# Split of the input loads on the sync queue and later scheduling of the weight preparation across the five engines

A Trainium2 kernel in raw Bass, reviewed for correctness before it was run.

## The reference

~~~python
import numpy as np
import jax
import jax.numpy as jnp
def _softmax(x, axis=-1):
    return jax.nn.softmax(x, axis=axis)
def _gelu(x):
    return jax.nn.gelu(x, approximate=True)
def _silu(x):
    return jax.nn.silu(x)
def _sigmoid(x):
    return jax.nn.sigmoid(x)
def _layernorm(x, axis=-1, eps=1e-05):
    m = jnp.mean(x, axis=axis, keepdims=True)
    v = jnp.var(x, axis=axis, keepdims=True)
    return (x - m) / jnp.sqrt(v + eps)
def _scatter_add(tgt, idx, src, axis=0):
    return tgt.at[idx].add(src)
def _segment_sum(src, seg, n):
    return jax.ops.segment_sum(src, seg, n)
kernel_name = 'mk_adj_resnorm_d2_adj_r2_bb3e44'
def setup_inputs(seed: int=0):
    np.random.seed(seed)
    _w = jnp.asarray
    def _rec_inputs():
        import jax
        import jax.numpy as jnp
        _gk = jax.random.key(seed)
        x = -0.0002928 + 1 * jax.random.normal(jax.random.fold_in(_gk, 1), (64, 128, 128), jnp.float32)
        _a = jax.random.bernoulli(jax.random.fold_in(_gk, 2), 0.03125, (64, 128, 128))
        _a = jnp.logical_or(_a, jnp.swapaxes(_a, -1, -2))
        _a = jnp.logical_or(_a, jnp.eye(128, dtype=bool))
        adj = _a.astype(jnp.int32)
        _nm = jnp.ones((64, 128), dtype=bool)
        nodemask = jnp.where(_nm, 1.0, 0.0).astype(jnp.float32)
        return (x, adj, nodemask)
    x, adj, nodemask = _rec_inputs()
    def _L0_gnn_setup():
        import jax, jax.numpy as jnp
        import numpy as np
        LEAKY_SLOPE = 0.2
        NEG_INF = -9000000000000000.0
        def _edge_scores(h, a_k):
            e = jnp.einsum('bid,bjd->bij', h * a_k[:, 0], h)
            return jax.nn.leaky_relu(e, negative_slope=LEAKY_SLOPE)
        key = jax.random.key(seed)
        k1, k2, k3, k4, k5, k6 = jax.random.split(key, 6)
        B, N, D = (32, 256, 128)
        hidden = jax.random.normal(k1, (B, N, D), dtype=jnp.float32)
        adj = jax.random.randint(k2, (B, N, N), 0, 5, dtype=jnp.int32)
        a_0 = jax.random.normal(k3, (D, 1), dtype=jnp.float32)
        a_1 = jax.random.normal(k4, (D, 1), dtype=jnp.float32)
        a_2 = jax.random.normal(k5, (D, 1), dtype=jnp.float32)
        a_3 = jax.random.normal(k6, (D, 1), dtype=jnp.float32)
        return {'hidden': hidden, 'adj': adj, 'a_0': a_0, 'a_1': a_1, 'a_2': a_2, 'a_3': a_3}
    _L0_gnn_all = _L0_gnn_setup()
    _L0_gnn_in = {k: v for k, v in _L0_gnn_all.items() if k in ('a_0', 'a_1', 'a_2', 'a_3')}
    del _L0_gnn_all
    def _L1_gnn_setup():
        import jax, jax.numpy as jnp
        import numpy as np
        D_MODEL = 128
        NUM_REL = 40
        def _direction(x, W, Wg, b, bg, adj, rel_ids):
            h = x @ W.T
            g = h @ Wg.T
            vals = (h[:, :, None, :] + b) * jax.nn.sigmoid(g[:, :, None, :] + bg)
            onehot = (adj[..., None] == rel_ids).astype(h.dtype)
            return jnp.einsum('bnmr,bmrd->bnd', onehot, vals)
        key = jax.random.key(seed)
        ks = jax.random.split(key, 16)
        B, N, d = (2, 256, D_MODEL)
        s = 0.02
        inp = {'node': jax.random.normal(ks[0], (B, N, d), dtype=jnp.float32), 'node_mask': jnp.ones((B, N), dtype=jnp.float32), 'adj_mat': jax.random.randint(ks[1], (B, N, N), 0, 41, dtype=jnp.int32), 'W_fwd': jax.random.normal(ks[2], (d, d), dtype=jnp.float32) * s, 'W_bwd': jax.random.normal(ks[3], (d, d), dtype=jnp.float32) * s, 'W_loop': jax.random.normal(ks[4], (d, d), dtype=jnp.float32) * s, 'Wg_fwd': jax.random.normal(ks[5], (d, d), dtype=jnp.float32) * s, 'Wg_bwd': jax.random.normal(ks[6], (d, d), dtype=jnp.float32) * s, 'Wg_loop': jax.random.normal(ks[7], (d, d), dtype=jnp.float32) * s, 'b_fwd': jax.random.normal(ks[8], (NUM_REL - 1, d), dtype=jnp.float32) * s, 'b_bwd': jax.random.normal(ks[9], (NUM_REL - 1, d), dtype=jnp.float32) * s, 'b_loop': jax.random.normal(ks[10], (1, d), dtype=jnp.float32) * s, 'bg_fwd': jax.random.normal(ks[11], (NUM_REL - 1, d), dtype=jnp.float32) * s, 'bg_bwd': jax.random.normal(ks[12], (NUM_REL - 1, d), dtype=jnp.float32) * s, 'bg_loop': jax.random.normal(ks[13], (1, d), dtype=jnp.float32) * s}
        return inp
    _L1_gnn_all = _L1_gnn_setup()
    _L1_gnn_in = {k: v for k, v in _L1_gnn_all.items() if k in ('W_fwd', 'W_bwd', 'W_loop', 'Wg_fwd', 'Wg_bwd', 'Wg_loop', 'b_fwd', 'b_bwd', 'b_loop', 'bg_fwd', 'bg_bwd', 'bg_loop')}
    del _L1_gnn_all
    return {'x': x, 'adj': adj, 'nodemask': nodemask, 'L0_gnn_a_0': _L0_gnn_in['a_0'], 'L0_gnn_a_1': _L0_gnn_in['a_1'], 'L0_gnn_a_2': _L0_gnn_in['a_2'], 'L0_gnn_a_3': _L0_gnn_in['a_3'], 'L1_gnn_W_fwd': _L1_gnn_in['W_fwd'], 'L1_gnn_W_bwd': _L1_gnn_in['W_bwd'], 'L1_gnn_W_loop': _L1_gnn_in['W_loop'], 'L1_gnn_Wg_fwd': _L1_gnn_in['Wg_fwd'], 'L1_gnn_Wg_bwd': _L1_gnn_in['Wg_bwd'], 'L1_gnn_Wg_loop': _L1_gnn_in['Wg_loop'], 'L1_gnn_b_fwd': _L1_gnn_in['b_fwd'], 'L1_gnn_b_bwd': _L1_gnn_in['b_bwd'], 'L1_gnn_b_loop': _L1_gnn_in['b_loop'], 'L1_gnn_bg_fwd': _L1_gnn_in['bg_fwd'], 'L1_gnn_bg_bwd': _L1_gnn_in['bg_bwd'], 'L1_gnn_bg_loop': _L1_gnn_in['bg_loop']}
def reference(x, adj, nodemask, L0_gnn_a_0, L0_gnn_a_1, L0_gnn_a_2, L0_gnn_a_3, L1_gnn_W_fwd, L1_gnn_W_bwd, L1_gnn_W_loop, L1_gnn_Wg_fwd, L1_gnn_Wg_bwd, L1_gnn_Wg_loop, L1_gnn_b_fwd, L1_gnn_b_bwd, L1_gnn_b_loop, L1_gnn_bg_fwd, L1_gnn_bg_bwd, L1_gnn_bg_loop):
    import jax
    import jax.numpy as jnp
    def _L0_gnn_ref(hidden, adj, a_0, a_1, a_2, a_3):
        import jax, jax.numpy as jnp
        import numpy as np
        LEAKY_SLOPE = 0.2
        NEG_INF = -9000000000000000.0
        def _edge_scores(h, a_k):
            e = jnp.einsum('bid,bjd->bij', h * a_k[:, 0], h)
            return jax.nn.leaky_relu(e, negative_slope=LEAKY_SLOPE)
        h = hidden
        e_0 = _edge_scores(h, a_0)
        e_1 = _edge_scores(h, a_1)
        e_2 = _edge_scores(h, a_2)
        e_3 = _edge_scores(h, a_3)
        scores = jnp.where(adj == 1, e_0, NEG_INF)
        scores = jnp.where(adj == 2, e_1, scores)
        scores = jnp.where(adj == 3, e_2, scores)
        scores = jnp.where(adj == 4, e_3, scores)
        alpha = jax.nn.softmax(scores, axis=-1)
        return jnp.einsum('bij,bjd->bid', alpha, h)
    def _L1_gnn_ref(node, node_mask, adj_mat, W_fwd, W_bwd, W_loop, Wg_fwd, Wg_bwd, Wg_loop, b_fwd, b_bwd, b_loop, bg_fwd, bg_bwd, bg_loop):
        import jax, jax.numpy as jnp
        import numpy as np
        D_MODEL = 128
        NUM_REL = 40
        def _direction(x, W, Wg, b, bg, adj, rel_ids):
            h = x @ W.T
            g = h @ Wg.T
            vals = (h[:, :, None, :] + b) * jax.nn.sigmoid(g[:, :, None, :] + bg)
            onehot = (adj[..., None] == rel_ids).astype(h.dtype)
            return jnp.einsum('bnmr,bmrd->bnd', onehot, vals)
        rels = jnp.arange(2, NUM_REL + 1, dtype=adj_mat.dtype)
        rel1 = jnp.array([1], dtype=adj_mat.dtype)
        adj_t = jnp.swapaxes(adj_mat, -1, -2)
        out = _direction(node, W_fwd, Wg_fwd, b_fwd, bg_fwd, adj_mat, rels)
        out = out + _direction(node, W_bwd, Wg_bwd, b_bwd, bg_bwd, adj_t, rels)
        out = out + _direction(node, W_loop, Wg_loop, b_loop, bg_loop, adj_t, rel1)
        return jax.nn.relu(out)
    x = _layernorm(x + _L0_gnn_ref(x, adj, L0_gnn_a_0, L0_gnn_a_1, L0_gnn_a_2, L0_gnn_a_3), axis=-1)
    x = _layernorm(x + _L1_gnn_ref(x, nodemask, adj, L1_gnn_W_fwd, L1_gnn_W_bwd, L1_gnn_W_loop, L1_gnn_Wg_fwd, L1_gnn_Wg_bwd, L1_gnn_Wg_loop, L1_gnn_b_fwd, L1_gnn_b_bwd, L1_gnn_b_loop, L1_gnn_bg_fwd, L1_gnn_bg_bwd, L1_gnn_bg_loop), axis=-1)
    return x
_drawn_inputs = setup_inputs
def setup_inputs(seed=0):
    import zlib
    import numpy as np
    out = dict(_drawn_inputs(seed))
    spreads = {}
    factors = {'L1_gnn_Wg_loop': 8.0, 'L1_gnn_bg_loop': 22.462}
    for name, (base, spread) in spreads.items():
        noise = np.random.default_rng([zlib.crc32(name.encode()), seed]).standard_normal(out[name].shape)
        drawn = base * np.exp(spread * noise) if base else spread * noise
        out[name] = jnp.asarray(drawn.astype(out[name].dtype))
    for name, factor in factors.items():
        out[name] = (out[name] * factor).astype(out[name].dtype)
    return out
~~~

## The kernel before

This version passed the check below.

~~~python
from contextlib import ExitStack
import concourse.bass as bass
from concourse import mybir
ALU = mybir.AluOpType
ACT = mybir.ActivationFunctionType
F32 = mybir.dt.float32
BF16 = mybir.dt.bfloat16
I32 = mybir.dt.int32
AX_X = mybir.AxisListType.X
AX_XY = mybir.AxisListType.XY
P = 128
G = 4
W = G * P
SLOPE = 0.2
EPS = 1e-5
PENALTY = 2.0 ** 120
NEG_INF = -9000000000000000.0
KINDS = 4
RELATIONS = 40
LOOP, FWD, BWD = range(3)
FLOAT_MAX = 3.0e38
AHEAD = 5
ORDER = {
    "tensor": "turn_probs:1 products:0 attend:1 turn_y:2 sums:3 gates:2",
    "scalar": "tanhs:3 turned_probs:1 weigh:-1 relu:0 absent:-1 mask:2 turned_y:2 exp:0",
    "vector": "values:3 centre:2 scores:0 residual1:1 stats1:1 residual2:3 stats2:3",
    "gpsimd": "norm1:1 norm2:3",
    "sync": "load:-5 store:5",
}
def program(nc, x, x_t, adj, a_0, a_all, w, wg_t, b_loop, b_fwd, b_bwd, out):
    n_groups = x.shape[0] // G
    x_v = x.rearrange("(k g) n d -> k n g d", g=G)
    x_t_v = x_t.rearrange("(k g) d n -> k d g n", g=G)
    adj_v = adj.rearrange("(k g) n d -> k n g d", g=G)
    out_v = out.rearrange("(k g) n d -> k n g d", g=G)
    with ExitStack() as ctx:
        def sb(name, shape, dt=F32):
            return ctx.enter_context(nc.sbuf_tensor(name, shape, dt))
        def ps(name, shape, dt=F32):
            return ctx.enter_context(nc.psum_tensor(name, shape, dt))
        def sem(name):
            return ctx.enter_context(nc.semaphore(name))
        warm = sb("warm", [P, P])
        ident = sb("ident", [P, P])
        penalties = sb("penalties", [P, P], BF16)
        mean_row = sb("mean_row", [1, P])
        ones_col = sb("ones_col", [P, 1])
        minus_half = sb("minus_half", [P, G])
        a_col = sb("a_col", [P, 1])
        table_loader = sb("table_loader", [P, 1])
        w_rows = sb("w_rows", [P, 3, P])
        w_mid = sb("w_mid", [P, P])
        wg_s = sb("wg_s", [P, 3, P])
        w_both = sb("w_both", [P, 2 * P])
        w_stats = sb("w_stats", [P, 6])
        w_mean = sb("w_mean", [P, 2])
        b_rows = sb("b_rows", [1, 2 * P])
        x_wide = G * (P + 1)
        inputs = sb("inputs", [P, n_groups * (x_wide + 2 * W)])
        xt_at = n_groups * x_wide
        adj_at = n_groups * (x_wide + W)
        x_all = inputs[:, 0:xt_at].rearrange("p (g d) -> p g d", d=P + 1)
        adj_all = inputs[:, adj_at:adj_at + n_groups * W].bitcast(I32)
        def x_s(g):
            return x_all[:, g * G:(g + 1) * G]
        def xt(g):
            return inputs[:, xt_at + g * W:xt_at + (g + 1) * W].rearrange("p (g d) -> p g d", g=G)
        def adj_s(g, n=1):
            return adj_all[:, g * W:(g + n) * W].rearrange("p (g d) -> p g d", d=P)
        mask = sb("mask", [P, 4 * G, P])
        absent = sb("absent", [P, 4 * G, P], BF16)
        n_pairs = n_groups // 2
        sums = sb("sums", [P, 2, n_pairs + 1])
        sum_rows = sb("sum_rows", [P, 1])
        general = sb("general", [1, 1], I32)
        xat = sb("xat", [P, 2, G, P])
        rel4 = sb("rel4", [P, 2, G, P])
        nscore = sb("nscore", [P, 2, G, P])
        nmax = sb("nmax", [P, 2, G])
        prob = sb("prob", [P, 2, G, P])
        rz = sb("rz", [P, 2, G])
        prob_t = sb("prob_t", [P, 2, G, P])
        res1 = sb("res1", [P, 2, G, P])
        st1 = sb("st1", [P, 2, G, 3])
        rs1 = sb("rs1", [P, 2, 2, G])
        y = sb("y", [P, 4, G, P])
        y_t = sb("y_t", [P, 2, G, P])
        th = sb("th", [P, 2, G, P])
        vals = sb("vals", [P, 2, G, P])
        res2 = sb("res2", [P, 2, G, P])
        st2 = sb("st2", [P, 2, G, 3])
        rs2 = sb("rs2", [P, 2, 2, G])
        cent = sb("cent", [P, G, P])
        out_s = sb("out_s", [P, 2, G, P])
        p_e = ps("p_e", [P, G, P])
        p_ut = ps("p_ut", [P, G, P])
        p_o = ps("p_o", [P, 2, 2, 2 * P])
        p_yt = ps("p_yt", [P, G, P])
        p_hg = ps("p_hg", [P, G, 2, P])
        p_ag = ps("p_ag", [P, G, P])
        table_loaded = sem("table_loaded")
        warm_ready = sem("warm_ready")
        warmed = sem("warmed")
        w_loaded = sem("w_loaded")
        a_loaded = sem("a_loaded")
        b_loaded = sem("b_loaded")
        x_loaded = [sem(f"x_loaded{g}") for g in range(n_groups)]
        xt_loaded = [sem(f"xt_loaded{g}") for g in range(n_groups)]
        adj_loaded = [sem(f"adj_loaded{g}") for g in range(n_groups)]
        stored = [sem(f"stored{i}") for i in range(2)]
        const_done = sem("const_done")
        ident_done = sem("ident_done")
        w_step = sem("w_step")
        w_pe = sem("w_pe")
        w_ready = sem("w_ready")
        sum_done = sem("sum_done")
        general_known = sem("general_known")
        mask_done = sem("mask_done")
        absent_done = sem("absent_done")
        xat_done = sem("xat_done")
        e_done = sem("e_done")
        rel4_done = sem("rel4_done")
        score_done = sem("score_done")
        exp_done = sem("exp_done")
        tu_done = sem("tu_done")
        ut_done = sem("ut_done")
        av_done = sem("av_done")
        rz_done = sem("rz_done")
        r1_done = sem("r1_done")
        st1_done = sem("st1_done")
        var1_done = sem("var1_done")
        rstd1_done = sem("rstd1_done")
        y_done = sem("y_done")
        y3_done = sem("y3_done")
        ty_done = sem("ty_done")
        yt_done = sem("yt_done")
        hg_done = [sem(f"hg_done{h}") for h in range(2)]
        tanh_done = [sem(f"tanh_done{h}") for h in range(2)]
        vals_done = [sem(f"vals_done{h}") for h in range(2)]
        ag_done = [sem(f"ag_done{h}") for h in range(2)]
        r2_done = sem("r2_done")
        st2_done = sem("st2_done")
        var2_done = sem("var2_done")
        rstd2_done = sem("rstd2_done")
        cent_done = sem("cent_done")
        out_done = sem("out_done")
        wait_over = {nc.vector: sem("dve_wait_over"), nc.gpsimd: sem("pool_wait_over"),
                     nc.sync: sem("sp_wait_over")}
        n_graphs = x.shape[0]
        n_rel = [1, b_fwd.shape[0], b_bwd.shape[0]]
        g_adj = sb("g_adj", [P, P], I32)
        g_x = sb("g_x", [P, P])
        g_a = sb("g_a", [P, KINDS])
        g_w = sb("g_w", [P, 3, 2, P])
        g_adjf = sb("g_adjf", [P, 2, P])
        g_xt = sb("g_xt", [P, P])
        g_xa = sb("g_xa", [P, KINDS, P])
        g_fifth = sb("g_fifth", [P, KINDS, P])
        g_leaky = sb("g_leaky", [P, KINDS, P])
        g_is = sb("g_is", [P, KINDS, P], I32)
        g_score = sb("g_score", [P, P])
        g_nmax = sb("g_nmax", [P, 1])
        g_prob = sb("g_prob", [P, P])
        g_z = sb("g_z", [P, 1])
        g_rz = sb("g_rz", [P, 1])
        g_prob_t = sb("g_prob_t", [P, P])
        g_res = sb("g_res", [P, P])
        g_stats = sb("g_stats", [P, 6])
        g_mv = sb("g_mv", [P, 2])
        g_var = sb("g_var", [P, 1])
        g_rstd = sb("g_rstd", [P, 1])
        g_y = sb("g_y", [P, P])
        g_y_t = sb("g_y_t", [P, P])
        g_hg = sb("g_hg", [P, 3, 2, P])
        g_rel = sb("g_rel", [P, 1])
        g_bias, at = [], 0
        for n in n_rel:
            g_bias.append(inputs[:, at:at + n * 2 * P].rearrange("p (r d) -> p r d", d=2 * P))
            at += n * 2 * P
        g_sel = sb("g_sel", [P, P])
        g_h = sb("g_h", [P, P])
        g_g = sb("g_g", [P, P])
        g_tanh = sb("g_tanh", [P, P])
        g_vals = sb("g_vals", [P, P])
        g_acc = sb("g_acc", [P, P])
        g_out = sb("g_out", [P, P])
        first_rel = [1, 2, 2]
        terms = sum(n_rel)
        biases = [b_loop, b_fwd, b_bwd]
        g_a_loaded = sem("g_a_loaded")
        g_w_made = sem("g_w_made")
        g_w_ready = sem("g_w_ready")
        g_loaded = sem("g_loaded")
        g_stored = sem("g_stored")
        g_adjf_ready = sem("g_adjf_ready")
        g_turned = sem("g_turned")
        g_xt_ready = sem("g_xt_ready")
        g_xa_ready = sem("g_xa_ready")
        g_e_made = sem("g_e_made")
        g_attn = sem("g_attn")
        g_score_ready = sem("g_score_ready")
        g_prob_ready = sem("g_prob_ready")
        g_prob_turned = sem("g_prob_turned")
        g_prob_t_ready = sem("g_prob_t_ready")
        g_attended = sem("g_attended")
        g_rz_ready = sem("g_rz_ready")
        g_res_ready = sem("g_res_ready")
        g_stats_ready = sem("g_stats_ready")
        g_mv_ready = sem("g_mv_ready")
        g_var_ready = sem("g_var_ready")
        g_rstd_ready = sem("g_rstd_ready")
        g_y_ready = sem("g_y_ready")
        g_y_turned = sem("g_y_turned")
        g_y_t_ready = sem("g_y_t_ready")
        g_hg_made = sem("g_hg_made")
        g_hg_ready = sem("g_hg_ready")
        g_rel_set = sem("g_rel_set")
        g_bias_loaded = sem("g_bias_loaded")
        g_gate_in = sem("g_gate_in")
        g_tanh_ready = sem("g_tanh_ready")
        g_vals_ready = sem("g_vals_ready")
        g_term_made = sem("g_term_made")
        g_term_added = sem("g_term_added")
        g_out_ready = sem("g_out_ready")
        def each_term(eng, b, f, start=None):
            before = 0
            for direction in (LOOP, FWD, BWD):
                if start is not None:
                    start(b, direction)
                with eng.Fori(0, n_rel[direction]) as j:
                    f(b * terms + before + j, direction, j)
                before += n_rel[direction]
        def general_sync(sp):
            sp.wait_ge(general_known, 1)
            found = sp.value_load(general[0:1, 0:1], min_val=0, max_val=1)
            for k in range(2):
                sp.wait_ge(stored[k], 16 * (n_groups // 2 + k))
            with sp.If(found > 0):
                sp.dma_start(g_a[:], a_all).then_inc(g_a_loaded, 16)
                for direction, of in enumerate(biases):
                    sp.dma_start(g_bias[direction], of.rearrange("(a r) d -> a r d", a=1)
                                 .broadcast_to([P, n_rel[direction], 2 * P])).then_inc(g_bias_loaded, 16)
                with sp.Fori(0, n_graphs) as b:
                    sp.dma_start(g_x[:], x[b]).then_inc(g_loaded, 16)
                    sp.dma_start(g_adj[:], adj[b]).then_inc(g_loaded, 16)
                    sp.wait_ge(g_out_ready, b + 1)
                    sp.dma_start(out[b], g_out[:]).then_inc(g_stored, 16)
                    wait_alone(nc.sync, g_stored, 16 * (b + 1))
            sp.nop()
        def general_pool(pool):
            pool.wait_ge(general_known, 1)
            found = pool.value_load(general[0:1, 0:1], min_val=0, max_val=1)
            with pool.If(found > 0):
                with pool.Fori(0, 2 * n_graphs) as n:
                    wait_alone(nc.gpsimd, g_mv_ready, n + 1)
                    nc.gpsimd.tensor_scalar(g_var[:], g_mv[:, 1:2], EPS, None, ALU.add).then_inc(g_var_ready, 1)
                    pool.wait_ge(g_var_ready, n + 1)
                    nc.gpsimd.tensor_tensor(g_rstd[:], g_var[:], minus_half[:, 0:1], ALU.pow)\
                        .then_inc(g_rstd_ready, 1)
            pool.nop()
        def general_scalar(act):
            act.wait_ge(general_known, 1)
            found = act.value_load(general[0:1, 0:1], min_val=0, max_val=1)
            with act.If(found > 0):
                with act.Fori(0, n_graphs) as b:
                    act.wait_ge(g_score_ready, b + 1)
                    nc.scalar.activation(g_prob[:], g_score[:], ACT.Exp, bias=g_nmax[:], accum_out=g_z[:])\
                        .then_inc(g_prob_ready, 1)
                    def tanh_of_gate(n, direction, j):
                        act.wait_ge(g_gate_in, 3 * (n + 1))
                        nc.scalar.activation(g_tanh[:], g_g[:], ACT.Tanh, scale=0.5).then_inc(g_tanh_ready, 1)
                    each_term(act, b, tanh_of_gate)
            act.nop()
        def general_vector(dve):
            dve.wait_ge(general_known, 1)
            found = dve.value_load(general[0:1, 0:1], min_val=0, max_val=1)
            with dve.If(found > 0):
                dve.wait_ge(g_w_made, 6)
                nc.vector.tensor_copy(g_w[:, LOOP], p_hg[:, 0]).then_inc(g_w_ready, 1)
                nc.vector.tensor_copy(g_w[:, FWD], p_hg[:, 1]).then_inc(g_w_ready, 1)
                nc.vector.tensor_copy(g_w[:, BWD], p_hg[:, 2]).then_inc(g_w_ready, 1)
                dve.wait_ge(g_a_loaded, 16)
                dve.wait_ge(g_bias_loaded, 16 * 3)
                with dve.Fori(0, n_graphs) as b:
                    def stats(n):
                        dve.wait_ge(g_res_ready, n)
                        nc.vector.bn_stats(g_stats[:], g_res[:]).then_inc(g_stats_ready, 1)
                        wait_alone(nc.vector, g_stats_ready, n)
                        nc.vector.bn_aggr(g_mv[:], g_stats[:]).then_inc(g_mv_ready, 1)
                        dve.wait_ge(g_rstd_ready, n)
                    dve.wait_ge(g_loaded, 32 * (b + 1))
                    nc.vector.tensor_copy(g_adjf[:, 0], g_adj[:]).then_inc(g_adjf_ready, 1)
                    dve.wait_ge(g_turned, 2 * (b + 1))
                    nc.vector.tensor_copy(g_xt[:], p_o[:, 1, 0, 0:P]).then_inc(g_xt_ready, 1)
                    nc.vector.tensor_copy(g_adjf[:, 1], p_o[:, 1, 1, 0:P]).then_inc(g_xt_ready, 1)
                    dve.wait_ge(g_xt_ready, 2 * (b + 1))
                    for k in range(KINDS):
                        nc.vector.tensor_scalar(g_xa[:, k], g_xt[:], g_a[:, k:k + 1], None, ALU.mult)\
                            .then_inc(g_xa_ready, 1)
                    dve.wait_ge(g_e_made, b + 1)
                    nc.vector.tensor_scalar(g_fifth[:], p_e[:], SLOPE, None, ALU.mult).then_inc(g_attn, 1)
                    own = 2 + 2 * KINDS + 1
                    dve.wait_ge(g_attn, own * b + 1)
                    nc.vector.tensor_tensor(g_leaky[:], p_e[:], g_fifth[:], ALU.max).then_inc(g_attn, 1)
                    for k in range(KINDS):
                        nc.vector.tensor_scalar(g_is[:, k], g_adjf[:, 0], float(k + 1), None, ALU.is_equal)\
                            .then_inc(g_attn, 1)
                    nc.vector.memset(g_score[:], NEG_INF).then_inc(g_attn, 1)
                    for k in range(KINDS):
                        wait_alone(nc.vector, g_attn, own * b + 3 + KINDS + k)
                        nc.vector.copy_predicated(g_score[:], g_is[:, k], g_leaky[:, k]).then_inc(g_attn, 1)
                    dve.wait_ge(g_attn, own * (b + 1))
                    nc.vector.tensor_reduce(g_nmax[:], g_score[:], AX_X, ALU.max, negate=True)\
                        .then_inc(g_score_ready, 1)
                    dve.wait_ge(g_prob_turned, b + 1)
                    nc.vector.tensor_copy(g_prob_t[:], p_ut[:, 0]).then_inc(g_prob_t_ready, 1)
                    nc.vector.reciprocal(g_rz[:], g_z[:]).then_inc(g_rz_ready, 1)
                    dve.wait_ge(g_rz_ready, b + 1)
                    dve.wait_ge(g_attended, b + 1)
                    nc.vector.scalar_tensor_tensor(out=g_res[:], in0=p_o[:, 0, 0, 0:P], scalar=g_rz[:], in1=g_x[:],
                                                   op0=ALU.mult, op1=ALU.add).then_inc(g_res_ready, 1)
                    stats(2 * b + 1)
                    nc.vector.tensor_scalar(g_y[:], g_res[:], g_mv[:, 0:1], g_rstd[:], ALU.subtract, ALU.mult)\
                        .then_inc(g_y_ready, 1)
                    dve.wait_ge(g_y_turned, b + 1)
                    nc.vector.tensor_copy(g_y_t[:], p_yt[:, 0]).then_inc(g_y_t_ready, 1)
                    dve.wait_ge(g_hg_made, b + 1)
                    nc.vector.tensor_copy(g_hg[:], p_hg[:, 0:3]).then_inc(g_hg_ready, 1)
                    nc.vector.memset(g_acc[:], 0.0).then_inc(g_hg_ready, 1)
                    dve.wait_ge(g_hg_ready, 2 * (b + 1))
                    def set_relation(b, direction):
                        nc.vector.memset(g_rel[:], float(first_rel[direction])).then_inc(g_rel_set, 1)
                    def term(n, direction, j):
                        dve.wait_ge(g_rel_set, n + b * 3 + direction + 1)
                        nc.vector.tensor_scalar(g_sel[:], g_adjf[:, 1 if direction == FWD else 0], g_rel[:], 0.5,
                                                ALU.is_equal, ALU.mult).then_inc(g_gate_in, 1)
                        bias = g_bias[direction][:, bass.ds(j, 1)].rearrange("p a n -> p (a n)")
                        nc.vector.tensor_tensor(g_h[:], g_hg[:, direction, 0], bias[:, 0:P], ALU.add)\
                            .then_inc(g_gate_in, 1)
                        nc.vector.tensor_tensor(g_g[:], g_hg[:, direction, 1], bias[:, P:2 * P], ALU.add)\
                            .then_inc(g_gate_in, 1)
                        dve.wait_ge(g_gate_in, 3 * (n + 1))
                        nc.vector.tensor_scalar(g_rel[:], g_rel[:], 1.0, None, ALU.add).then_inc(g_rel_set, 1)
                        dve.wait_ge(g_tanh_ready, n + 1)
                        nc.vector.scalar_tensor_tensor(out=g_vals[:], in0=g_tanh[:], scalar=1.0, in1=g_h[:],
                                                       op0=ALU.add, op1=ALU.mult).then_inc(g_vals_ready, 1)
                        dve.wait_ge(g_term_made, n + 1)
                        nc.vector.tensor_tensor(g_acc[:], p_ag[:, 0], g_acc[:], ALU.add).then_inc(g_term_added, 1)
                        dve.wait_ge(g_rel_set, n + b * 3 + direction + 2)
                        dve.wait_ge(g_term_added, n + 1)
                    each_term(dve, b, term, set_relation)
                    dve.wait_ge(g_term_added, terms * (b + 1))
                    nc.vector.scalar_tensor_tensor(out=g_res[:], in0=g_acc[:], scalar=0.0, in1=g_y[:],
                                                   op0=ALU.max, op1=ALU.add).then_inc(g_res_ready, 1)
                    stats(2 * b + 2)
                    nc.vector.tensor_scalar(g_out[:], g_res[:], g_mv[:, 0:1], g_rstd[:], ALU.subtract, ALU.mult)\
                        .then_inc(g_out_ready, 1)
            dve.nop()
        def general_tensor(pe):
            pe.wait_ge(general_known, 1)
            found = pe.value_load(general[0:1, 0:1], min_val=0, max_val=1)
            with pe.If(found > 0):
                pe.wait_ge(st2_done, 2 * n_groups)
                for k in range(3):
                    nc.tensor.transpose(p_hg[:, k, 0], w_rows[:, k], ident[:]).then_inc(g_w_made, 1)
                    nc.tensor.matmul(p_hg[:, k, 1], w_rows[:, k], wg_s[:, k], start=True, stop=True)\
                        .then_inc(g_w_made, 1)
                pe.wait_ge(g_w_ready, 3)
                with pe.Fori(0, n_graphs) as b:
                    pe.wait_ge(g_loaded, 32 * (b + 1))
                    nc.tensor.transpose(p_o[:, 1, 0, 0:P], g_x[:], ident[:]).then_inc(g_turned, 1)
                    pe.wait_ge(g_adjf_ready, b + 1)
                    nc.tensor.transpose(p_o[:, 1, 1, 0:P], g_adjf[:, 0], ident[:]).then_inc(g_turned, 1)
                    pe.wait_ge(g_xa_ready, KINDS * (b + 1))
                    for k in range(KINDS):
                        last = nc.tensor.matmul(p_e[:, k], g_xa[:, k], g_xt[:], start=True, stop=True)
                    last.then_inc(g_e_made, 1)
                    pe.wait_ge(g_prob_ready, b + 1)
                    nc.tensor.transpose(p_ut[:, 0], g_prob[:], ident[:]).then_inc(g_prob_turned, 1)
                    pe.wait_ge(g_prob_t_ready, b + 1)
                    nc.tensor.matmul(p_o[:, 0, 0, 0:P], g_prob_t[:], g_x[:], start=True, stop=True).then_inc(g_attended, 1)
                    pe.wait_ge(g_y_ready, b + 1)
                    nc.tensor.transpose(p_yt[:, 0], g_y[:], ident[:]).then_inc(g_y_turned, 1)
                    pe.wait_ge(g_y_t_ready, b + 1)
                    for k in range(3):
                        last = nc.tensor.matmul(p_hg[:, k], g_y_t[:], g_w[:, k], start=True, stop=True)
                    last.then_inc(g_hg_made, 1)
                    def sum_of_relation(n, direction, j):
                        pe.wait_ge(g_vals_ready, n + 1)
                        nc.tensor.matmul(p_ag[:, 0], g_sel[:], g_vals[:], start=True, stop=True)\
                            .then_inc(g_term_made, 1)
                    each_term(pe, b, sum_of_relation)
            pe.nop()
        block = ctx.enter_context(nc.Block())
        def wait_alone(eng, semaphore, value):
            eng.wait_ge(semaphore, value)
            eng.sem_inc(wait_over[eng], 1)
        def half(h):
            return slice(h * G // 2, (h + 1) * G // 2)
        def run(eng, stages):
            steps = [(name, int(lag)) for name, lag in (s.split(":") for s in ORDER[eng].split())]
            assert sorted(stages) == sorted(name for name, _ in steps)
            lags = [lag for _, lag in steps]
            for turn in range(min(lags), n_groups + max(lags)):
                for name, lag in steps:
                    if 0 <= turn - lag < n_groups:
                        stages[name](turn - lag)
        def absents_for(g):
            return g + 1 if g < 2 else g // 2 + 2
        @block.sync
        def _(sp):
            def load(g):
                if g >= AHEAD + 1:
                    sp.wait_ge(e_done, g - AHEAD)
                sp.dma_start(xt(g), x_t_v[g]).then_inc(xt_loaded[g], 16)
                sp.dma_start(adj_s(g), adj_v[g]).then_inc(adj_loaded[g], 16)
                sp.dma_start(x_s(g)[:, :, 0:P], x_v[g]).then_inc(x_loaded[g], 16)
                if g == 1:
                    sp.dma_start(w_rows[:], w.rearrange("k f d -> f k d")).then_inc(w_loaded, 16)
                    sp.dma_start(wg_s[:], wg_t.rearrange("k f e -> f k e")).then_inc(w_loaded, 16)
            def store(g):
                k = g % 2
                if g == n_groups - 1:
                    for h in range(2):
                        sp.wait_ge(out_done, 2 * g + h + 1)
                        sp.dma_start(out_v[g, :, half(h)], out_s[:, k, half(h)]).then_inc(stored[k], 16)
                    return
                sp.wait_ge(out_done, 2 * g + 2)
                sp.dma_start(out_v[g], out_s[:, k]).then_inc(stored[k], 16)
            run("sync", {"load": load, "store": store})
            general_sync(sp)
        @block.gpsimd
        def _(pool):
            nc.gpsimd.memset(ident[:], 0.0).then_inc(const_done, 1)
            nc.gpsimd.memset(penalties[:], 0.0).then_inc(const_done, 1)
            nc.gpsimd.memset(mean_row[:], 1.0 / P).then_inc(const_done, 1)
            nc.gpsimd.memset(ones_col[:], 1.0).then_inc(const_done, 1)
            nc.gpsimd.memset(minus_half[:], -0.5).then_inc(const_done, 1)
            pool.wait_ge(const_done, 2)
            for m, fill in ((ident, 1.0), (penalties, -PENALTY)):
                nc.gpsimd.affine_select(out=m[:], in_=m[:], compare_op=ALU.not_equal, fill=fill, base=0,
                                        pattern=[[-1, P]], channel_multiplier=1).then_inc(ident_done, 1)
            nc.gpsimd.memset(x_all[:, :, P:P + 1], 1.0).then_inc(const_done, 1)
            nc.gpsimd.memset(sums[:, 1, n_pairs:], 0.0).then_inc(const_done, 1)
            pool.wait_ge(const_done, 7)
            def norm1(g):
                k = g % 2
                pool.wait_ge(st1_done, 2 * (g + 1))
                nc.gpsimd.tensor_scalar(rs1[:, k, 0], st1[:, k, :, 2], 1.0 / P, EPS, ALU.mult, ALU.add)\
                    .then_inc(var1_done, 1)
                pool.wait_ge(var1_done, g + 1)
                if g >= 2:
                    pool.wait_ge(y_done, 3 * (g - 1))
                nc.gpsimd.tensor_tensor(rs1[:, k, 1], rs1[:, k, 0], minus_half[:], ALU.pow).then_inc(rstd1_done, 1)
                pool.wait_ge(rstd1_done, g + 1)
                if g >= 4:
                    pool.wait_ge(r2_done, g - 3)
                    pool.wait_ge(ty_done, g - 3)
                nc.gpsimd.tensor_scalar(y[:, g % 4, G - 1], res1[:, k, G - 1], st1[:, k, G - 1, 1:2],
                                        rs1[:, k, 1, G - 1:G], ALU.subtract, ALU.mult).then_inc(y3_done, 1)
            def norm2(g):
                k = g % 2
                pool.wait_ge(st2_done, 2 * (g + 1))
                nc.gpsimd.tensor_scalar(rs2[:, k, 0], st2[:, k, :, 2], 1.0 / P, EPS, ALU.mult, ALU.add)\
                    .then_inc(var2_done, 1)
                if g >= 1:
                    pool.wait_ge(out_done, 2 * g)
                nc.gpsimd.tensor_tensor(cent[:], res2[:, k], st2[:, k, :, 1:2].broadcast_to([P, G, P]),
                                        ALU.subtract).then_inc(cent_done, 1)
                pool.wait_ge(var2_done, g + 1)
                nc.gpsimd.tensor_tensor(rs2[:, k, 1], rs2[:, k, 0], minus_half[:], ALU.pow).then_inc(rstd2_done, 1)
                pool.wait_ge(cent_done, g + 1)
                pool.wait_ge(rstd2_done, g + 1)
                if g >= 2:
                    pool.wait_ge(stored[k], 16 * (g // 2))
                for h in range(2):
                    nc.gpsimd.tensor_tensor(out_s[:, k, half(h)], cent[:, half(h)],
                                            rs2[:, k, 1, half(h), None].broadcast_to([P, G // 2, P]),
                                            ALU.mult).then_inc(out_done, 1)
            run("gpsimd", {"norm1": norm1, "norm2": norm2})
            general_pool(pool)
        @block.scalar
        def _(act):
            def absents(g):
                if g < 2:
                    act.wait_ge(adj_loaded[g], 16)
                    nc.scalar.activation(absent[:, g * G:(g + 1) * G], adj_s(g), ACT.Relu, scale=-1.0, bias=1.0,
                                         accum_out=sums[:, 0, (1 - g) * n_pairs:(1 - g) * n_pairs + 1])\
                        .then_inc(absent_done, 1)
                    return
                if g % 2:
                    return
                for of in (g, g + 1):
                    act.wait_ge(adj_loaded[of], 16)
                if g >= 4:
                    act.wait_ge(e_done, g - 2)
                s = g % 4
                nc.scalar.activation(absent[:, s * G:(s + 2) * G], adj_s(g, 2), ACT.Relu, scale=-1.0, bias=1.0,
                                     accum_out=sums[:, 0, g // 2:g // 2 + 1]).then_inc(absent_done, 1)
            def masks(g):
                if g % 2:
                    return
                for of in (g, g + 1):
                    act.wait_ge(adj_loaded[of], 16)
                if g >= 4:
                    for h in range(2):
                        act.wait_ge(ag_done[h], g - 2)
                s = g % 4
                nc.scalar.activation(mask[:, s * G:(s + 2) * G], adj_s(g, 2), ACT.Relu,
                                     accum_out=sums[:, 1, g // 2:g // 2 + 1]).then_inc(mask_done, 1)
            def weigh(g):
                k = g % 2
                if g == 0:
                    act.wait_ge(a_loaded, 16)
                act.wait_ge(xt_loaded[g], 16)
                if g >= 2:
                    act.wait_ge(e_done, g - 1)
                nc.scalar.activation(xat[:, k], xt(g), ACT.Copy, scale=a_col[:]).then_inc(xat_done, 1)
            def rel(g):
                k = g % 2
                act.wait_ge(e_done, g + 1)
                if g >= 2:
                    act.wait_ge(score_done, G * (g - 1))
                nc.scalar.activation(rel4[:, k], p_e[:], ACT.Relu, scale=1.0 / SLOPE - 1.0).then_inc(rel4_done, 1)
            def exps(g):
                k = g % 2
                if g >= 2:
                    act.wait_ge(tu_done, g - 1)
                for i in range(G):
                    act.wait_ge(score_done, G * g + i + 1)
                    nc.scalar.activation(prob[:, k, i], nscore[:, k, i], ACT.Exp, scale=-1.0,
                                         bias=nmax[:, k, i:i + 1]).then_inc(exp_done, 1)
            def evac_ut(g):
                if g == 0:
                    act.wait_ge(w_pe, 1)
                    nc.scalar.activation(w_both[:, 0:P], p_hg[:, 0, 0], ACT.Copy, scale=0.5).then_inc(w_ready, 1)
                    nc.scalar.activation(w_both[:, P:2 * P], p_hg[:, 0, 1], ACT.Copy).then_inc(w_ready, 1)
                act.wait_ge(tu_done, g + 1)
                if g >= 2:
                    act.wait_ge(av_done, g - 1)
                nc.scalar.activation(prob_t[:, g % 2], p_ut[:], ACT.Copy).then_inc(ut_done, 1)
            def evac_yt(g):
                act.wait_ge(ty_done, g + 1)
                if g >= 2:
                    act.wait_ge(hg_done[1], g - 1)
                nc.scalar.activation(y_t[:, g % 2], p_yt[:], ACT.Copy, bias=1.0).then_inc(yt_done, 1)
            def tanhs(g):
                k = g % 2
                for h in range(2):
                    act.wait_ge(hg_done[h], g + 1)
                    if g >= 2:
                        act.wait_ge(vals_done[h], g - 1)
                    nc.scalar.activation(th[:, k, half(h)], p_hg[:, half(h), 1], ACT.Tanh, scale=0.5)\
                        .then_inc(tanh_done[h], 1)
            nc.scalar.dma_start(a_col[:], a_0).then_inc(a_loaded, 16)
            nc.scalar.dma_start(b_rows[:], b_loop).then_inc(b_loaded, 16)
            act.wait_ge(const_done, 5)
            nc.scalar.activation(table_loader[:], minus_half[:, 0:1], ACT.Exp).then_inc(table_loaded, 1)
            run("scalar", {"weigh": weigh, "turned_probs": evac_ut, "absent": absents, "mask": masks, "relu": rel,
                           "turned_y": evac_yt, "exp": exps, "tanhs": tanhs})
            general_scalar(act)
        @block.vector
        def _(dve):
            nc.vector.memset(warm[:], 0.0).then_inc(warm_ready, 1)
            def prepare_w():
                dve.wait_ge(w_loaded, 16 * 2)
                nc.vector.bn_stats(w_stats[:], w_rows[:, LOOP]).then_inc(w_step, 1)
                dve.wait_ge(w_step, 1)
                nc.vector.bn_aggr(w_mean[:], w_stats[:]).then_inc(w_step, 1)
                dve.wait_ge(w_step, 2)
                nc.vector.tensor_scalar(w_mid[:], w_rows[:, LOOP], w_mean[:, 0:1], None, ALU.subtract)\
                    .then_inc(w_step, 1)
            def scores(g):
                k = g % 2
                dve.wait_ge(rel4_done, g + 1)
                if g >= 2:
                    dve.wait_ge(exp_done, G * (g - 1))
                for i in range(G):
                    nc.vector.tensor_tensor_reduce(nscore[:, k, i], p_e[:, i], rel4[:, k, i], -SLOPE, FLOAT_MAX,
                                                   ALU.add, ALU.min, nmax[:, k, i:i + 1]).then_inc(score_done, 1)
                if g == 0:
                    prepare_w()
            def residual1(g):
                k = g % 2
                dve.wait_ge(av_done, g + 1)
                nc.vector.reciprocal(rz[:, k].rearrange("p (a b) -> p a b", a=2), p_o[:, :, :, P]).then_inc(rz_done, 1)
                dve.wait_ge(rz_done, g + 1)
                if g >= 2:
                    dve.wait_ge(y_done, 3 * (g - 1))
                    dve.wait_ge(y3_done, g - 1)
                for i in range(G):
                    nc.vector.scalar_tensor_tensor(out=res1[:, k, i], in0=p_o[:, i // 2, i % 2, 0:P],
                                                   scalar=rz[:, k, i:i + 1], in1=x_s(g)[:, i, 0:P], op0=ALU.mult,
                                                   op1=ALU.add).then_inc(r1_done, 1)
            def stats1(g):
                k = g % 2
                for h in range(2):
                    dve.wait_ge(r1_done, G * g + 2 * h + 2)
                    nc.vector.bn_stats(st1[:, k, half(h)].rearrange("p a c -> p (a c)"),
                                       res1[:, k, half(h)].rearrange("p a d -> p d a")).then_inc(st1_done, 1)
            def centre(g):
                k = g % 2
                dve.wait_ge(rstd1_done, g + 1)
                dve.wait_ge(st1_done, 2 * (g + 1))
                if g >= 4:
                    dve.wait_ge(r2_done, g - 3)
                    dve.wait_ge(ty_done, g - 3)
                for i in range(G - 1):
                    nc.vector.scalar_tensor_tensor(out=y[:, g % 4, i], in0=res1[:, k, i], scalar=st1[:, k, i, 1:2],
                                                   in1=rs1[:, k, 1, i:i + 1].broadcast_to([P, P]),
                                                   op0=ALU.subtract, op1=ALU.mult).then_inc(y_done, 1)
            def values(g):
                k = g % 2
                for h in range(2):
                    dve.wait_ge(tanh_done[h], g + 1)
                    if g >= 2:
                        dve.wait_ge(ag_done[h], g - 1)
                    nc.vector.scalar_tensor_tensor(out=vals[:, k, half(h)], in0=th[:, k, half(h)], scalar=1.0,
                                                   in1=p_hg[:, half(h), 0], op0=ALU.add, op1=ALU.mult)\
                        .then_inc(vals_done[h], 1)
            def residual2(g):
                dve.wait_ge(ag_done[0], g + 1)
                dve.wait_ge(ag_done[1], g + 1)
                if g >= 2:
                    dve.wait_ge(cent_done, g - 1)
                dve.wait_ge(y_done, 3 * (g + 1))
                dve.wait_ge(y3_done, g + 1)
                nc.vector.scalar_tensor_tensor(out=res2[:, g % 2], in0=p_ag[:], scalar=0.0, in1=y[:, g % 4],
                                               op0=ALU.max, op1=ALU.add).then_inc(r2_done, 1)
            def stats2(g):
                k = g % 2
                dve.wait_ge(r2_done, g + 1)
                for h in range(2):
                    nc.vector.bn_stats(st2[:, k, half(h)].rearrange("p a c -> p (a c)"),
                                       res2[:, k, half(h)].rearrange("p a d -> p d a")).then_inc(st2_done, 1)
            run("vector", {"scores": scores, "residual1": residual1, "stats1": stats1, "centre": centre,
                           "values": values, "residual2": residual2, "stats2": stats2})
            dve.wait_ge(mask_done, n_pairs)
            dve.wait_ge(const_done, 7)
            nc.vector.tensor_reduce(sum_rows[:], sums[:], AX_XY, ALU.add).then_inc(sum_done, 1)
            dve.wait_ge(sum_done, 2)
            nc.vector.tensor_scalar(general[:], p_e[0:1, 0, 0:1], float(x.shape[0] * P * P), None,
                                    ALU.is_gt).then_inc(general_known, 1)
            general_vector(dve)
        @block.tensor
        def _(pe):
            pe.wait_ge(warm_ready, 1)
            for i in range(10):
                nc.tensor.matmul(p_ag[:, 0], warm[:], warm[:], start=True, stop=True).then_inc(warmed, 1)
            pe.wait_ge(ident_done, 2)
            def products(g):
                k, s = g % 2, g % 4
                if g >= 1:
                    pe.wait_ge(score_done, G * g)
                pe.wait_ge(absent_done, absents_for(g))
                nc.tensor.matmul(p_e[:], penalties[:], absent[:, s * G:(s + 1) * G], start=True, stop=False,
                                 skip_group_check=True)
                pe.wait_ge(xat_done, g + 1)
                for i in range(G):
                    last = nc.tensor.matmul(p_e[:, i], xat[:, k, i], xt(g)[:, i], start=False, stop=(i == G - 1),
                                            skip_group_check=True)
                last.then_inc(e_done, 1)
            def mix_weights():
                pe.wait_ge(w_step, 3)
                pe.wait_ge(b_loaded, 16)
                pe.wait_ge(const_done, 7)
                nc.tensor.matmul(p_hg[:, 0], mean_row[:], b_rows[:], start=True, stop=False, skip_group_check=True)
                nc.tensor.matmul(p_hg[:, 0, 0], w_mid[:], ident[:], start=False, stop=False, skip_group_check=True)
                nc.tensor.matmul(p_hg[:, 0, 1], w_mid[:], wg_s[:, LOOP], start=False, stop=True,
                                 skip_group_check=True).then_inc(w_pe, 1)
            def transpose_u(g):
                if g == 0:
                    mix_weights()
                else:
                    pe.wait_ge(ut_done, g)
                for i in range(G):
                    pe.wait_ge(exp_done, G * g + i + 1)
                    last = nc.tensor.transpose(p_ut[:, i], prob[:, g % 2, i], ident[:])
                last.then_inc(tu_done, 1)
            def attend(g):
                pe.wait_ge(ut_done, g + 1)
                pe.wait_ge(x_loaded[g], 16)
                if g >= 1:
                    pe.wait_ge(r1_done, G * g)
                for i in range(G):
                    last = nc.tensor.matmul(p_o[:, i // 2, i % 2, 0:P + 1], prob_t[:, g % 2, i], x_s(g)[:, i],
                                            start=True, stop=True)
                last.then_inc(av_done, 1)
            def transpose_y(g):
                if g >= 1:
                    pe.wait_ge(yt_done, g)
                for i in range(G):
                    if i < G - 1:
                        pe.wait_ge(y_done, 3 * g + i + 1)
                    else:
                        pe.wait_ge(y3_done, g + 1)
                    last = nc.tensor.transpose(p_yt[:, i], y[:, g % 4, i], ident[:])
                last.then_inc(ty_done, 1)
            def gates(g):
                if g == 0:
                    pe.wait_ge(w_ready, 2)
                pe.wait_ge(yt_done, g + 1)
                for h in range(2):
                    if g >= 1:
                        pe.wait_ge(vals_done[h], g)
                    for i in range(2 * h, 2 * h + 2):
                        last = nc.tensor.matmul(p_hg[:, i], y_t[:, g % 2, i], w_both[:], start=True, stop=True)
                    last.then_inc(hg_done[h], 1)
            def neighbours(g):
                s = g % 4
                if g >= 1:
                    pe.wait_ge(r2_done, g)
                pe.wait_ge(mask_done, g // 2 + 1)
                for h in range(2):
                    pe.wait_ge(vals_done[h], g + 1)
                    for i in range(2 * h, 2 * h + 2):
                        last = nc.tensor.matmul(p_ag[:, i], mask[:, s * G + i], vals[:, g % 2, i], start=True, stop=True)
                    last.then_inc(ag_done[h], 1)
            run("tensor", {"turn_probs": transpose_u, "turn_y": transpose_y, "products": products, "attend": attend,
                           "gates": gates, "sums": neighbours})
            pe.wait_ge(sum_done, 1)
            nc.tensor.matmul(p_e[0:1, 0, 0:1], sum_rows[:], ones_col[:], start=True, stop=True)\
                .then_inc(sum_done, 1)
            general_tensor(pe)
def kernel(x, adj, nodemask, L0_gnn_a_0, L0_gnn_a_1, L0_gnn_a_2, L0_gnn_a_3,
           L1_gnn_W_fwd, L1_gnn_W_bwd, L1_gnn_W_loop, L1_gnn_Wg_fwd, L1_gnn_Wg_bwd, L1_gnn_Wg_loop,
           L1_gnn_b_fwd, L1_gnn_b_bwd, L1_gnn_b_loop, L1_gnn_bg_fwd, L1_gnn_bg_bwd, L1_gnn_bg_loop):
    import numpy as np
    import concourse.bacc as bacc
    from concourse.bass_utils import run_bass_kernel_spmd
    def turned(a):
        return np.asarray(a).T
    def b_and_bg(b, bg):
        return np.concatenate([b, bg], axis=1)
    arrays = {
        "x": x, "x_t": np.swapaxes(np.asarray(x), 1, 2), "adj": adj, "a_0": L0_gnn_a_0,
        "a_all": np.concatenate([L0_gnn_a_0, L0_gnn_a_1, L0_gnn_a_2, L0_gnn_a_3], axis=1),
        "w": np.stack([L1_gnn_W_loop, L1_gnn_W_fwd, L1_gnn_W_bwd]),
        "wg_t": np.stack([turned(L1_gnn_Wg_loop), turned(L1_gnn_Wg_fwd), turned(L1_gnn_Wg_bwd)]),
        "b_loop": b_and_bg(L1_gnn_b_loop, L1_gnn_bg_loop),
        "b_fwd": b_and_bg(L1_gnn_b_fwd, L1_gnn_bg_fwd), "b_bwd": b_and_bg(L1_gnn_b_bwd, L1_gnn_bg_bwd),
    }
    arrays = {name: np.ascontiguousarray(a) for name, a in arrays.items()}
    nc = bacc.Bacc("TRN2", target_bir_lowering=False, num_devices=1)
    aps = {name: nc.dram_tensor(name, a.shape, mybir.dt.from_np(a.dtype), kind="ExternalInput").ap()
           for name, a in arrays.items()}
    out = nc.dram_tensor("out", arrays["x"].shape, F32, kind="ExternalOutput").ap()
    program(nc, **aps, out=out)
    r = run_bass_kernel_spmd(nc, [arrays], core_ids=[0])
    return r.results[0]["out"]
~~~

## The change

The change gets the first scores started sooner. The sync queue now issues `xt` and `adj` one turn ahead of `x` and the weights. The weight work moves off the first group's critical path: `prepare_w` runs after the second group's scores, `mix_weights` after the first `attend`, and the copies into `w_both` just before the first `turned_y` evacuation. The arithmetic is meant to stay the same.

~~~diff
--- before.py
+++ after.py
@@ -24,9 +24,9 @@
     "tensor": "turn_probs:1 products:0 attend:1 turn_y:2 sums:3 gates:2",
     "scalar": "tanhs:3 turned_probs:1 weigh:-1 relu:0 absent:-1 mask:2 turned_y:2 exp:0",
     "vector": "values:3 centre:2 scores:0 residual1:1 stats1:1 residual2:3 stats2:3",
     "gpsimd": "norm1:1 norm2:3",
-    "sync": "load:-5 store:5",
+    "sync": "load_scores:-5 load_values:-4 store:5",
 }
 def program(nc, x, x_t, adj, a_0, a_all, w, wg_t, b_loop, b_fwd, b_bwd, out):
     n_groups = x.shape[0] // G
     x_v = x.rearrange("(k g) n d -> k n g d", g=G)
@@ -408,15 +408,16 @@
         def absents_for(g):
             return g + 1 if g < 2 else g // 2 + 2
         @block.sync
         def _(sp):
-            def load(g):
+            def load_scores(g):
                 if g >= AHEAD + 1:
                     sp.wait_ge(e_done, g - AHEAD)
                 sp.dma_start(xt(g), x_t_v[g]).then_inc(xt_loaded[g], 16)
                 sp.dma_start(adj_s(g), adj_v[g]).then_inc(adj_loaded[g], 16)
+            def load_values(g):
                 sp.dma_start(x_s(g)[:, :, 0:P], x_v[g]).then_inc(x_loaded[g], 16)
-                if g == 1:
+                if g == 0:
                     sp.dma_start(w_rows[:], w.rearrange("k f d -> f k d")).then_inc(w_loaded, 16)
                     sp.dma_start(wg_s[:], wg_t.rearrange("k f e -> f k e")).then_inc(w_loaded, 16)
             def store(g):
                 k = g % 2
@@ -426,9 +427,9 @@
                         sp.dma_start(out_v[g, :, half(h)], out_s[:, k, half(h)]).then_inc(stored[k], 16)
                     return
                 sp.wait_ge(out_done, 2 * g + 2)
                 sp.dma_start(out_v[g], out_s[:, k]).then_inc(stored[k], 16)
-            run("sync", {"load": load, "store": store})
+            run("sync", {"load_scores": load_scores, "load_values": load_values, "store": store})
             general_sync(sp)
         @block.gpsimd
         def _(pool):
             nc.gpsimd.memset(ident[:], 0.0).then_inc(const_done, 1)
@@ -530,17 +531,17 @@
                     act.wait_ge(score_done, G * g + i + 1)
                     nc.scalar.activation(prob[:, k, i], nscore[:, k, i], ACT.Exp, scale=-1.0,
                                          bias=nmax[:, k, i:i + 1]).then_inc(exp_done, 1)
             def evac_ut(g):
+                act.wait_ge(tu_done, g + 1)
+                if g >= 2:
+                    act.wait_ge(av_done, g - 1)
+                nc.scalar.activation(prob_t[:, g % 2], p_ut[:], ACT.Copy).then_inc(ut_done, 1)
+            def evac_yt(g):
                 if g == 0:
                     act.wait_ge(w_pe, 1)
                     nc.scalar.activation(w_both[:, 0:P], p_hg[:, 0, 0], ACT.Copy, scale=0.5).then_inc(w_ready, 1)
                     nc.scalar.activation(w_both[:, P:2 * P], p_hg[:, 0, 1], ACT.Copy).then_inc(w_ready, 1)
-                act.wait_ge(tu_done, g + 1)
-                if g >= 2:
-                    act.wait_ge(av_done, g - 1)
-                nc.scalar.activation(prob_t[:, g % 2], p_ut[:], ACT.Copy).then_inc(ut_done, 1)
-            def evac_yt(g):
                 act.wait_ge(ty_done, g + 1)
                 if g >= 2:
                     act.wait_ge(hg_done[1], g - 1)
                 nc.scalar.activation(y_t[:, g % 2], p_yt[:], ACT.Copy, bias=1.0).then_inc(yt_done, 1)
@@ -577,9 +578,9 @@
                     dve.wait_ge(exp_done, G * (g - 1))
                 for i in range(G):
                     nc.vector.tensor_tensor_reduce(nscore[:, k, i], p_e[:, i], rel4[:, k, i], -SLOPE, FLOAT_MAX,
                                                    ALU.add, ALU.min, nmax[:, k, i:i + 1]).then_inc(score_done, 1)
-                if g == 0:
+                if g == 1:
                     prepare_w()
             def residual1(g):
                 k = g % 2
                 dve.wait_ge(av_done, g + 1)
@@ -668,11 +669,9 @@
                 nc.tensor.matmul(p_hg[:, 0, 0], w_mid[:], ident[:], start=False, stop=False, skip_group_check=True)
                 nc.tensor.matmul(p_hg[:, 0, 1], w_mid[:], wg_s[:, LOOP], start=False, stop=True,
                                  skip_group_check=True).then_inc(w_pe, 1)
             def transpose_u(g):
-                if g == 0:
-                    mix_weights()
-                else:
+                if g >= 1:
                     pe.wait_ge(ut_done, g)
                 for i in range(G):
                     pe.wait_ge(exp_done, G * g + i + 1)
                     last = nc.tensor.transpose(p_ut[:, i], prob[:, g % 2, i], ident[:])
@@ -685,8 +684,10 @@
                 for i in range(G):
                     last = nc.tensor.matmul(p_o[:, i // 2, i % 2, 0:P + 1], prob_t[:, g % 2, i], x_s(g)[:, i],
                                             start=True, stop=True)
                 last.then_inc(av_done, 1)
+                if g == 0:
+                    mix_weights()
             def transpose_y(g):
                 if g >= 1:
                     pe.wait_ge(yt_done, g)
                 for i in range(G):
~~~

## The check

The check is the build for the chip, then a run in the instruction-level simulator with its race detector on. The run must end, and the outputs must be finite and agree with the reference within bounds. The ways it can end:

A. it passes
B. a data race: two accesses to the same memory (SBUF, PSUM or DRAM) that nothing orders, a PSUM bank conflict among them
C. a semaphore race: a wait that different increments can meet, or an increment or clear that is not ordered with a wait and can change what the wait sees
D. deadlock or hang: instructions wait on each other for ever, whether the build finds the cycle, the simulator stops, or the run times out
E. NaN or inf turns up in an output or on the way
F. wrong values: finite, but they differ from the reference by more than the check allows
G. a read of memory that was never written or still holds another tile's data, or an access out of bounds
H. the build refuses the kernel: no space, an operand or instruction that the hardware rules do not allow, or a check of the builder such as low-precision accumulation
I. the chip stops the program with an error

## The review, before the run

There are 64 graphs and G = 4, so `n_groups` is 16.

**Least trusted place: `attend(0)` and the ones column of `x_all`.**
- The writer is Pool: `nc.gpsimd.memset(x_all[:, :, P:P + 1], 1.0).then_inc(const_done, 1)`. It is the sixth `const_done` increment and is issued after both `affine_select`s.
- The reader is PE: `attend` streams `x_s(g)[:, i]` into `p_o[:, i // 2, i % 2, 0:P + 1]`. That is 129 columns, so column P is read to form the softmax denominator.
- `attend` itself waits on `ut_done`, `x_loaded[g]` and, from g = 1, `r1_done`. `x_loaded` covers only the DMA into columns 0:P.
- In the old version PE ran `mix_weights` inside `transpose_u(0)`. Its `pe.wait_ge(const_done, 7)` therefore preceded `attend(0)` in PE's program and ordered the memset.
- PE's turn 1 is now `transpose_u(0)`, `products(1)`, `attend(0)`, then `mix_weights`. The wait comes after the four matmuls that need it.

Other paths from the memset to `attend(0)`:
- `pe.wait_ge(ident_done, 2)` covers only Pool work up to the `affine_select`s, which precede the memset.
- Act's `act.wait_ge(const_done, 5)` is met by the first five memsets, so `exp_done` and `ut_done` carry nothing about the sixth.
- DVE waits for `const_done` 7 only after its whole `run`, and sync never waits on it.
- Pool's own wait for 7 precedes `norm1(0)`, whose results come after `attend(0)`.

No path remains. The memset and the four matmuls of `attend(0)` touch the same SBUF bytes of `inputs` unordered. Later attends follow the wait inside `mix_weights` and are safe. In time the small memset very likely finishes long before `attend(0)`, so values would be right and no NaN would appear. The race detector judges ordering, not luck.

**Deadlock, traced and closed.**
- `mix_weights` waits for `w_step` 3 from `prepare_w`, which follows `scores(1)`. That needs `rel4_done` 2, then `e_done` 2, from `products(1)`, which PE issues before `attend(0)`.
- `attend(0)` needs `ut_done` 1. Act's turn 1 starts with `evac_ut(0)`, which no longer waits on `w_pe`.
- `evac_yt(0)` waits for `w_pe` at Act's turn 2; `mix_weights` ran at PE's turn 1. `gates(0)` then waits for `w_ready` 2 after `turn_y(0)`.

**Sync queue.**
- Turn t issues `load_scores(t+5)`, `load_values(t+4)` and `store(t-5)`.
- `load_scores(6)` waits for `e_done` 1 at turn 1, with `x` loaded through group 4.
- `store(0)` at turn 5 has scores through group 10 and values through group 9 in front of it, beyond what group 0 needs.
- Each input group has its own place in `inputs`, so nothing is overwritten.

**Semaphore counts.** `w_loaded` still receives 32 from two DMAs and is waited at 32. `w_step` reaches 3, `w_pe` 1 and `w_ready` 2. `stored` and `out_done` are unchanged.

**PSUM `p_hg`.** `mix_weights` writes it, Act reads it after `w_pe`, and `gates(0)` overwrites it after `w_ready`. There is no conflict. The accumulation flags inside `mix_weights` are unchanged.

**Other constants.** `ident` and `penalties` are covered by `ident_done`, and `mean_row` by the wait still inside `mix_weights`. `ones_col` is read at the end. The `sums` memset covers a column that no accumulator writes.

**Weights on PE.** `wg_s` and `w_mid` are ordered through `w_step` 3, since DVE waited for both weight DMAs.

**Numerics, shapes and build.** Operands, dtypes and formulas are untouched, and no buffer is added.

Chances: A 6%, B 87%, C 2%, D 1%, E 1%, F 1%, G 1%, H 0.5%, I 0.5%.

Forecast: B.

## The result

The version failed with a data race.

~~~text
RaceCondition: Single-core race (core 0)
READ(inputs) without proper synchronization with prior op WRITE(inputs) which is Pool instruction #13, but this READ is only synchronized with Pool instructions through #12.
Prior Instruction I-202 :  PL Memset out=[dt.float32@inputs_set+128:[[24640, 128], [129, 64]]] mode=Const constant=1065353216  update:S[const_done]++1
Current Instruction I-2059 :  PE Matmult wait:S[x_loaded0]>=16 out=[dt.float32@p_o_set:[[1024, 128], [1, 129]]] in=[dt.float32@inputs_set:[[24640, 128], [1, 129]], dt.float32@prob_t_set:[[1024, 128], [1, 128]]] start_tensor_calc=True stop_tensor_calc=True tile_size=(128, 128) tile_position=(0, 0) 
~~~

## The repair

A later version passed the same check. Against the failing version:

~~~diff
--- before.py
+++ after.py
@@ -664,7 +664,6 @@
             def mix_weights():
                 pe.wait_ge(w_step, 3)
                 pe.wait_ge(b_loaded, 16)
-                pe.wait_ge(const_done, 7)
                 nc.tensor.matmul(p_hg[:, 0], mean_row[:], b_rows[:], start=True, stop=False, skip_group_check=True)
                 nc.tensor.matmul(p_hg[:, 0, 0], w_mid[:], ident[:], start=False, stop=False, skip_group_check=True)
                 nc.tensor.matmul(p_hg[:, 0, 1], w_mid[:], wg_s[:, LOOP], start=False, stop=True,
@@ -679,6 +678,8 @@
             def attend(g):
                 pe.wait_ge(ut_done, g + 1)
                 pe.wait_ge(x_loaded[g], 16)
+                if g == 0:
+                    pe.wait_ge(const_done, 7)
                 if g >= 1:
                     pe.wait_ge(r1_done, G * g)
                 for i in range(G):
~~~

## Which parts matter

Each of these was run through the same check:

- only the part of the repair at lines 667 to 667 (from `pe.wait_ge(const_done, 7)`) of the failing version: failed with a data race, as before
- only the part of the repair at lines 682 to 682 (from `if g >= 1:`) of the failing version: passed the check

## Why

**The fault.** The fault is a wait that served two readers. Pool writes the ones column of `x_all` with `nc.gpsimd.memset(x_all[:, :, P:P + 1], 1.0).then_inc(const_done, 1)`. PE reads that column in `attend`, whose matmul streams `x_s(g)[:, i]`, all 129 columns, into `p_o[:, i // 2, i % 2, 0:P + 1]`. The last output column is the softmax denominator.

Inside `attend`, the waits are on `ut_done`, `x_loaded[g]` and, from g = 1, `r1_done`. The `x_loaded` DMA fills only columns `0:P`, so none of these names the memset.

**What ordered it before.** PE's steps run in the order `turn_probs:1 products:0 attend:1 ...`. In the earlier version `transpose_u(0)` called `mix_weights`, which contains `pe.wait_ge(const_done, 7)`. That wait preceded `attend(0)` in PE's program and so covered the memset by its position. `const_done` receives seven increments: five constants, then the ones column, then the `sums` memset.

The change moves the call to the end of `attend`, under `if g == 0:` after `last.then_inc(av_done, 1)`. PE now runs `transpose_u(0)`, `products(1)`, the four matmuls of `attend(0)`, and only then the wait.

**The message.** Each part matches the code.
- The write pattern starts at offset 128, with step 129 and count 64. That is column 128 of each of the 64 graphs, and 1065353216 is the bit pattern of 1.0.
- The read starts at offset 0 and covers 129 elements, with `wait:S[x_loaded0]>=16`. That is the first matmul of `attend(0)` (g = 0, i = 0). Element 128 is shared.
- "Only synchronized with Pool instructions through #12" says that PE's knowledge stops one instruction short of the memset. In Pool's program the second `affine_select` comes just before the memset, and `pe.wait_ge(ident_done, 2)` covers it. Which instruction is #12 is inferred, not printed.

No other path carries the memset to `attend(0)`. Act waits only for `const_done` 5. DVE waits for 7 only after its whole `run`. Pool's own wait for 7 precedes `norm1(0)`, and `norm1(0)` needs results that come after `attend(0)`.

**The repair.** Two edits were made, and the runs separate them.
- Adding `if g == 0:` and `pe.wait_ge(const_done, 7)` in `attend`, ahead of its matmuls, passed alone. All seven increments must have arrived before PE reads the column. Later attends follow in PE's order. This is a real ordering of the two accesses and does not merely quiet the checker.
- Deleting the wait from `mix_weights` alone failed with a data race, as before. With the new wait in place the old one is redundant: `mix_weights` follows `attend(0)` on PE, so `mean_row` is already covered. That deletion is tidying.

The rest of the change stays in the passing version and plays no part in the failure: the split into `load_scores` and `load_values`, the earlier weight DMAs, `prepare_w` at `g == 1` and the `w_both` copies in `evac_yt`.

**Not settled.** The run stopped at the race, so whether the values would have been wrong is not shown. Whether a smaller wait value, such as 6, would satisfy the checker is not run.

## On a chip

The ordering is absent from the program itself, so the hazard exists on a chip: the Trainium skill's architecture page says the engines run in parallel and are ordered only by semaphores, and calls unsynchronised access to shared memory a real hazard. If PE read first, the denominators would be built from leftover bytes. The memset is issued very early and `attend(0)` follows a long chain of loads, products and exponentials, so harm looks unlikely in practice, but no chip run is shown.

## The review in hindsight

The review was right. The deciding step was to ask what ordered each operand of `attend(0)` column by column, not buffer by buffer: "`x_loaded` covers only the DMA into columns 0:P." It then found the wait that had covered column P, in the old `transpose_u(0)`, and saw that "The wait comes after the four matmuls that need it."

It also closed the alternatives with values. `ident_done` 2 stops at the `affine_select`s, Act's wait stops at 5, DVE's wait for 7 comes too late, and so do the results of `norm1(0)` behind Pool's own wait for 7. The tool's "through #12" agrees with the first of these.

Its deadlock trace holds against the runs: the passing repair keeps the same schedule and ends. Its separation of a likely harmless timing from a missing order led to B and away from E or F.

## What to carry to other kernels

When a call that contains a semaphore wait is moved later in an engine's program, list every instruction it used to precede and ask which of them relied on that wait. A buffer may have two writers, such as a DMA for most columns and a memset for one; each needs its own order to the reader. Put the wait in the step that reads the data, as the passing repair does with `const_done` in `attend`.
